# A change to a kernel

A Trainium2 kernel in raw Bass. Each change is traced through the code before it is run; then its result is given, and at the end why.

## The inputs

From the reference program:

~~~python
kernel_name = 'mk_xattn_ffn_d2_seqx_r8_260b86'
~~~

The reference program's inputs, by name, type and shape:

~~~text
x: float32 [4, 256, 256]
ctx_1024: float32 [4, 256, 128]
L0_xattn_in_proj_w: float32 [256, 128]
L0_xattn_conv_w: float32 [256, 4]
L0_xattn_conv_b: float32 [256]
L0_xattn_x_proj_w: float32 [40, 256]
L0_xattn_dt_proj_w: float32 [256, 8]
L0_xattn_dt_proj_b: float32 [256]
L0_xattn_A_log: float32 [256, 16]
L0_xattn_D: float32 [256]
L0_ffn_Wr: float32 [256, 8]
L0_ffn_Wg: float32 [8, 256, 176]
L0_ffn_Wu: float32 [8, 256, 176]
L0_ffn_Wd: float32 [8, 176, 256]
L0_ffn_Sg: float32 [256, 704]
L0_ffn_Su: float32 [256, 704]
L0_ffn_Sd: float32 [704, 256]
L0_ffn_Wsg: float32 [256, 1]
L1_xattn_Wq: float32 [256, 2048]
L1_xattn_Wk: float32 [128, 2048]
L1_xattn_Wv: float32 [128, 2048]
L1_xattn_Wo: float32 [2048, 256]
L1_xattn_gq: float32 [128]
L1_xattn_gk: float32 [128]
L1_ffn_Wg: float32 [16, 256]
L1_ffn_W1: float32 [16, 176, 256]
L1_ffn_W3: float32 [16, 176, 256]
L1_ffn_W2: float32 [16, 256, 176]
L1_ffn_Ws1: float32 [352, 256]
L1_ffn_Ws3: float32 [352, 256]
L1_ffn_Ws2: float32 [256, 352]
~~~

## The kernel

This version passes the check below. Parts that the changes do not touch are left out, as marked.

~~~python
from contextlib import ExitStack
import concourse.bass as bass
from concourse import mybir
P = 128
F32 = mybir.dt.float32
F32R = mybir.dt.float32r
BF16 = mybir.dt.bfloat16
ALU = mybir.AluOpType
ACT = mybir.ActivationFunctionType
AX_X = mybir.AxisListType.X
B, L, DM = 4, 256, 256
T = B * L
NT = T // P
KD = DM // P
HALF = T // 2
TPH = HALF // P
CD = 128
EPS = 1e-5
DI, DS, DC, DR = 256, 16, 4, 8
G = DI // P
LP = L + DC - 1
NBC = 2 * DS
FE = 176
H, HD = 16, 128
HP = 2
NPAIR = H // HP
PC_CONV, PC_CB, PC_DTB, PC_D, PC_A = 0, DC, DC + 1, DC + 2, DC + 3
PC_XP = PC_A + DS
PC_N = PC_XP + 3 * NBC + DR
# ... lines 30 to 45 left out
def keep_warm(pe, sh, n, count):
    for _ in range(count):
        pe.matmul(sh.bank(n), sh.zeros[:, 0:P], sh.zeros[:, :], start=True, stop=True, skip_group_check=True)
def product3(pe, out, a, b, first, last):
    pe.matmul(out, a[0], b[0], start=first, stop=False, skip_group_check=True)
    pe.matmul(out, a[0], b[1], start=False, stop=False, skip_group_check=True)
    return pe.matmul(out, a[1], b[0], start=False, stop=last, skip_group_check=True)
def mixer_block(nc, sh, d, after):
    with ExitStack() as ctx:
        def sb(name, shape, dt=F32):
            return ctx.enter_context(nc.sbuf_tensor("m_" + name, shape, dt))
        def sem(name):
# ... lines 58 to 67 stand in the diff
        mv = sb("mv", [P, NT, 2])
        vare = sb("vare", [P, NT])
        rstd = sb("rstd", [P, NT])
        nmr = sb("nmr", [P, NT])
        rows = sb("rows", [NBC, 2, HALF])
        bc_hi = sb("bc_hi", [3 * NBC, 2, HALF], BF16)
        bc_r = sb("bc_r", [3 * NBC, 2, HALF])
        bc3 = sb("bc3", [3 * NBC, 2, HALF], BF16)
        dt_lo = sb("dt_lo", [DR + 1, 2, HALF])
        an = sb("an", [P, G, DS])
        ae = sb("ae", [P, G, DS])
        dgd = sb("dgd", [P, G, P])
# ... lines 80 to 85 stand in the diff
        b_all = sb("b_all", [P, DS, HALF])
        dbu = sb("dbu", [P, DBU_RING, G, HALF])
        hst = sb("hst", [P, HST_RING, G * HALF])
# ... lines 89 to 96 stand in the diff
        pads, xin, conv_step, u_ready, bc_psum, pre, pre_kept = (
            sem(n) for n in ("pads", "xin", "conv_step", "u_ready", "bc_psum", "pre", "pre_kept"))
        dt_ready, rows_ready, bc_hi_s, bc_step = (
            sem(n) for n in ("dt_ready", "rows_ready", "bc_hi_done", "bc_step"))
        ln_step, ln_rstd, z_ready = (sem(n) for n in ("ln_step", "ln_rstd", "z_ready"))
        sp_abs, sp_exp, sp_ln, delta_step = (sem(n) for n in ("sp_abs", "sp_exp", "sp_ln", "delta_step"))
        a_exp, a_ready, dg_ready = (sem(n) for n in ("a_exp", "a_ready", "dg_ready"))
# ... lines 104 to 110 stand in the diff
        STEPS = 2 * DS
        def da_banks(k):
            return sh.banks(4 + 2 * (k % 2), 2)
        def pre_banks(h):
            return sh.banks(6 if h == 0 else 0, 2)
        def xz_bank(h):
            return bank(4 + h)
        C_BANK, Y = bank(0), sh.banks(2, 2)
        def turned_bank(b):
            return bank(4 + b)
# ... lines 121 to 130 stand in the diff
                    sp.dma_start(d["b_rows"][h], rows[0:DS, h, :]).then_inc(rows_out[h], 16)
                    sp.wait_ge(rows_out[h], 16)
                    for q in range(BQ):
                        part = slice(q * DS // BQ, (q + 1) * DS // BQ)
                        if h == 1:
                            sp.wait_ge(dbu_ready, (q + 1) * DS // BQ)
                        sp.dma_start(b_all[:, part, :],
                                     d["b_rows"][h:h + 1, part, :].to_broadcast([P, DS // BQ, HALF])).then_inc(b_in[q], 16)
            @block.tensor
# ... lines 140 to 153 stand in the diff
                def steps_in(h):
                    pe.wait_ge(dt_ready, h + 1)
                    for g in range(G):
                        mm = pe.matmul(pre_banks(h)[:, g * HALF:(g + 1) * HALF], w_dt[:, g * P:(g + 1) * P],
                                       dt_lo[:, h, :], start=True, stop=True)
                    mm.then_inc(pre, 1)
                def skip(h):
                    for g in range(G):
                        mm = pe.matmul(Y[:, g * HALF:(g + 1) * HALF], dgd[:, g, :], u[:, h, g, :],
                                       start=True, stop=False, skip_group_check=True)
                    return mm
                def c_rows(k):
                    pe.matmul(C_BANK, sel[:, k % DS, :], bc3[:, k // DS, :], start=True, stop=True).then_inc(c_psum, 1)
                def added(k):
                    pe.wait_ge(hc_ready, k + 1)
                    for g in range(G):
                        mm = pe.matmul(Y[:, g * HALF:(g + 1) * HALF], ident[:, :], hc[:, k % 2, g, :],
                                       start=False, stop=False, skip_group_check=True)
                    mm.then_inc(y_added, 1)
                def turned(b):
                    h = b // 2
                    for lc in range(2):
                        for g in range(G):
# ... lines 177 to 192 stand in the diff
                for k in range(STEPS):
                    if k + 1 == DS:
                        pe.wait_ge(bc_step, BC_ALL(1))
                    pe.wait_ge(hc_ready, k + 1)
                    if k + 1 < STEPS:
                        c_rows(k + 1)
                    if k == DS:
                        pe.wait_ge(y_kept, 1)
                        skip(1)
                    added(k)
                for b in range(B):
                    pe.wait_ge(yz_ready, b // 2 + 1)
                    turned(b)
            @block.scalar
            def _(act):
                act.dma_start(chan[:, :, :], d["chan"]).then_inc(chan_in, 16)
# ... lines 209 to 219 stand in the diff
                def b_and_c(h):
                    act.activation(rows[:, h, :], xz_bank(h)[0:NBC, :], ACT.Copy).then_inc(rows_ready, 1)
                    act.activation(bc_hi[:, h, :], xz_bank(h)[0:3 * NBC, :], ACT.Copy).then_inc(bc_hi_s, 1)
                    act.wait_ge(bc_hi_s, 2 * h + 1)
                    act.activation(bc3[0:NBC, h, :], bc_hi[0:NBC, h, :], ACT.Copy).then_inc(bc_hi_s, 1)
                def decays(k):
                    h, n = k // DS, k % DS
                    if k >= 2:
                        act.wait_ge(scanned, k - 1)
                    for g in range(G):
                        ins = act.activation(
                            da_banks(k)[:, g * HALF:(g + 1) * HALF].rearrange("p (b l) -> p b l", b=2)[:, :, 1:L],
                            delta[:, h, g, :].rearrange("p (b l) -> p b l", b=2)[:, :, 1:L], ACT.Exp,
                            scale=an[:, g, n:n + 1])
                    ins.then_inc(da_ready, 1)
                act.wait_ge(ctx_in[0], 32)
# ... lines 236 to 246 stand in the diff
                act.wait_ge(sp_abs, 1)
                act.activation(sp_e[:, 0, :], sp_e[:, 0, :], ACT.Exp, scale=-1.0).then_inc(sp_exp, 1)
                act.activation(ae[:, :, :], chan[:, :, PC_A:PC_A + DS], ACT.Exp).then_inc(a_exp, 1)
                low_rank(1)
                act.wait_ge(delta_step, SP_W(0))
                act.activation(delta[:, 0, :, :], sp_w[:, 0, :].rearrange("p (g t) -> p g t", g=G), ACT.Ln).then_inc(sp_ln, 1)
                b_and_c(1)
                act.wait_ge(pre, 2)
                act.activation(sp_x[:, :], pre_banks(1), ACT.Copy).then_inc(pre_kept, 1)
                act.wait_ge(a_ready, 1)
                act.wait_ge(pads, DA_ZERO)
                act.wait_ge(delta_step, DELTA(0))
                for k in range(STEPS):
# ... lines 260 to 272 stand in the diff
                        act.wait_ge(y_added, DS)
                        act.activation(y_first[:, :, :], Y.rearrange("p (g t) -> p g t", g=G), ACT.Copy).then_inc(y_kept, 1)
                act.preload_act_table_set("silu_and_others")
                act.wait_ge(ln_step, LN_SHIFT)
                for h in range(2):
                    for t in range(TPH * h, TPH * h + TPH):
                        ins = act.activation(zs[:, t, :], x[:, t, :], ACT.Silu, bias=nmr[:, t:t + 1], scale=rstd[:, t:t + 1])
                    ins.then_inc(z_ready, 1)
            @block.gpsimd
# ... lines 282 to 289 stand in the diff
                        pool.wait_ge(delta_step, DU(h))
                    if n % (DS // BQ) == 0:
                        pool.wait_ge(b_in[n * BQ // DS], 16 * h + 16)
                    if k >= DBU_RING:
# ... lines 294 to 328 stand in the diff
                    dve.wait_ge(sp_exp, h + 1)
                    dve.tensor_scalar(sp_w[:, h, :], sp_e[:, h, :], 1.0, None, ALU.add).then_inc(delta_step, 1)
                def t_part(h):
                    dve.wait_ge(delta_step, SP_W(h))
                    dve.scalar_tensor_tensor(sp_e[:, h, :], sp_w[:, h, :], -1.0, sp_e[:, h, :],
                                             ALU.add, ALU.subtract).then_inc(delta_step, 1)
                def r_part(h):
                    dve.wait_ge(delta_step, SP_T(h))
                    dve.scalar_tensor_tensor(sp_r[:, h, :], pre_banks(0) if h == 0 else sp_x[:, :], 0.0, sp_e[:, h, :],
                                             ALU.max, ALU.subtract).then_inc(delta_step, 1)
                def delta_part(h):
                    dve.wait_ge(delta_step, SP_R(h))
                    dve.wait_ge(sp_ln, h + 1)
                    v = delta[:, h, :, :].rearrange("p g t -> p (g t)")
# ... lines 343 to 349 stand in the diff
                    dve.wait_ge(dbu_ready, k + 1)
                    if k >= HST_RING:
                        dve.wait_ge(hc_ready, k - HST_RING + 1)
                    dve.tensor_tensor_scan(hst[:, k % HST_RING, :], da_banks(k), dbu[:, k % DBU_RING, :, :].rearrange("p g t -> p (g t)"),
                                           0.0, ALU.mult, ALU.add).then_inc(scanned, 1)
                def weighted(k):
                    dve.wait_ge(scanned, k + 1)
                    dve.wait_ge(c_psum, k + 1)
                    if k >= 2:
                        dve.wait_ge(y_added, k - 1)
                    dve.tensor_tensor(hc[:, k % 2, :, :], hst[:, k % HST_RING, :].rearrange("p (g t) -> p g t", g=G),
                                      C_BANK.unsqueeze(1).to_broadcast([P, G, HALF]), ALU.mult).then_inc(hc_ready, 1)
                def gated_out(h):
# ... lines 363 to 366 left out
                    dve.wait_ge(z_ready, h + 1)
                    for g in range(G):
                        y = y_first[:, g, :] if h == 0 else Y[:, g * HALF:(g + 1) * HALF]
                        z = zs[:, TPH * h:TPH * h + TPH, :].rearrange("p (b g) l -> p b g l", g=G)[:, :, g, :]
                        ins = dve.tensor_tensor(yz[:, g, h * HALF:(h + 1) * HALF].rearrange("p (b l) -> p b l", b=2),
                                                y.rearrange("p (b l) -> p b l", b=2), z, ALU.mult)
                    ins.then_inc(yz_ready, 1)
                def residual(b):
                    dve.wait_ge(yT, b + 1)
# ... lines 376 to 397 stand in the diff
                dve.wait_ge(a_exp, 1)
# ... lines 399 to 418 stand in the diff
                    residual(b)
                    if b == 1:
                        dve.wait_ge(x_new, 2)
                        norm_statistics(dve, sh, after, 0)
class NormSems:
    def __init__(self, sem, routed):
        self.step, self.var, self.rstd, self.normed, self.turned, self.hi, self.lo = (
            sem(n) for n in ("step", "var", "rstd", "normed", "turned", "hi", "lo"))
        if routed:
            self.full = sem("full")
def norm_statistics(dve, sh, s, h):
    tiles = range(h * TPH, (h + 1) * TPH)
    for t in tiles:
        dve.bn_stats(sh.st[:, t, :], sh.x[:, t, :]).then_inc(s.step, 1)
    for n, t in enumerate(tiles):
        dve.wait_ge(s.step, 2 * TPH * h + n + 1)
        dve.bn_aggr(sh.mv[:, t, :], sh.st[:, t, :]).then_inc(s.step, 1)
    dve.wait_ge(s.step, 2 * TPH * (h + 1))
    dve.tensor_scalar(sh.vare[:, h * TPH:(h + 1) * TPH], sh.mv[:, h * TPH:(h + 1) * TPH, 1], EPS, None,
                      ALU.add).then_inc(s.var, 1)
def norm_deviation(pool, sh, s, h):
    pool.wait_ge(s.var, h + 1)
    pool.tensor_tensor(sh.rstd[:, h * TPH:(h + 1) * TPH], sh.vare[:, h * TPH:(h + 1) * TPH],
                       sh.mhalf[:, 0:TPH], ALU.pow).then_inc(s.rstd, 1)
def norm_vector(dve, sh, s):
    norm_statistics(dve, sh, s, 1)
    for h in range(2):
        dve.wait_ge(s.rstd, h + 1)
        for t in range(h * TPH, (h + 1) * TPH):
            dve.tensor_scalar(sh.xn[:, t, :], sh.x[:, t, :], sh.mv[:, t, 0:1], sh.rstd[:, t:t + 1],
                              ALU.subtract, ALU.mult).then_inc(s.normed, 1)
def norm_tensor(pe, sh, s):
    keep_warm(pe, sh, 0, 12)
    for h in range(2):
        for k in range(KD):
            for t in range(h * TPH, (h + 1) * TPH):
                pe.wait_ge(s.normed, t + 1)
                mm = pe.transpose(sh.bank(4 + KD * h + k)[:, (t % TPH) * P:(t % TPH + 1) * P],
                                  sh.xn[:, t, k * P:(k + 1) * P], sh.ident[:, :])
            mm.then_inc(s.turned, 1)
def norm_scalar(act, sh, s, full=None):
    for h in range(2):
        tok = slice(h * HALF, (h + 1) * HALF)
        for k in range(KD):
            act.wait_ge(s.turned, KD * h + k + 1)
            act.activation(sh.xT_hi[:, k, tok], sh.bank(4 + KD * h + k), ACT.Copy).then_inc(s.hi, 1)
            if full is not None:
                act.activation(full[:, k, tok], sh.bank(4 + KD * h + k), ACT.Copy).then_inc(s.full, 1)
def norm_lo_vector(dve, sh, s, full=None):
    for h in range(2):
        tok = slice(h * HALF, (h + 1) * HALF)
        for k in range(KD):
            dve.wait_ge(s.hi if full is None else s.full, KD * h + k + 1)
            whole = sh.bank(4 + KD * h + k) if full is None else full[:, k, tok]
            dve.tensor_tensor(sh.xT_lo[:, k, tok], whole, sh.xT_hi[:, k, tok], ALU.subtract).then_inc(s.lo, 1)
# ... lines 474 to 476 left out
def moe_block(nc, sh, tag, s, after, weights, router, scratch, experts, shared, groups, gated, out):
# ... lines 478 to 483 left out
    with ExitStack() as ctx:
        def sb(name, shape, dt=F32):
            return ctx.enter_context(nc.sbuf_tensor(f"{tag}_{name}", shape, dt))
        def sem(name):
            return ctx.enter_context(nc.semaphore(f"{tag}_{name}"))
        bank, ident, x = sh.bank, sh.ident, sh.x
# ... lines 490 to 519 left out
        wr_in, logits, route, ex_ready, cw_ready, cT_psum, cT_ready, cT_out = (
            sem(n) for n in ("wr_in", "logits", "route", "ex_ready", "cw_ready", "cT_psum", "cT_ready", "cT_out"))
        raw_in = [sem(f"raw_in{i}") for i in range(2)]
        comb_in = [sem(f"comb_in{i}") for i in range(2)]
        gu_hi_s, gu_lo_s, dn_hi_s, dn_lo_s = (sem(n) for n in ("gu_hi_done", "gu_lo_done", "dn_hi_done", "dn_lo_done"))
        gate_ps, up_ps, silu_s, su_s, hid_s, h_hi_s, h_lo_s, down_s = (
            sem(n) for n in ("gate_ps", "up_ps", "silu_done", "su_done", "hid_done", "h_hi_done", "h_lo_done", "down_done"))
        shared_ready = sem("shared_ready")
        if gated:
            gw_ready, gate_logit = sem("gw_ready"), sem("gate_logit")
        x_back = sem("x_back")
        if out is not None:
            stored = sem("stored")
# ... lines 533 to 536 left out
        with nc.Block() as block:
            def broadcast(sp, c):
                sp.wait_ge(hid_s, 2 * (c - 2) + 2)
                for a, b, e in segments(c - SC):
                    sp.dma_start(comb[a:b, c % 2, :], scratch[e:e + 1, :].to_broadcast([b - a, T])).then_inc(comb_in[c % 2], 16)
            @block.sync
            def _(sp):
                sp.dma_start(wr[:, :, :], router).then_inc(wr_in, 16)
                for c in range(NC):
                    if c >= 2:
                        sp.wait_ge(dn_lo_s, c - 1)
                    sp.dma_start(raw[:, c % 2, :], weights[c]).then_inc(raw_in[c % 2], 16)
                    if c == 3:
                        sp.wait_ge(cT_ready, 1)
# ... lines 551 to 553 left out
                        sp.wait_ge(cT_out, 16 * NT)
                    if c >= SC:
                        broadcast(sp, c)
                if out is not None:
                    for q in range(NT // 2):
                        sp.wait_ge(x_back, q + 1)
                        sp.dma_start(out.rearrange("(t p) f -> p t f", p=P)[:, 2 * q:2 * q + 2, :],
                                     x[:, 2 * q:2 * q + 2, :]).then_inc(stored, 16)
                    sp.wait_ge(stored, 16 * (NT // 2))
            @block.tensor
            def _(pe):
                norm_tensor(pe, sh, s)
                def gate_up(j, slot, half):
                    tok = slice(half * HALF, (half + 1) * HALF)
                    for what, (dst, done) in enumerate(((gate_bank(half), gate_ps), (up_bank(half), up_ps))):
                        for k in range(KD):
                            w = slice((what * KD + k) * P, (what * KD + k + 1) * P)
                            mm = product3(pe, dst, (gu_hi[:, slot, w], gu_lo[:, slot, w]),
                                          (sh.xT_hi[:, k, tok], sh.xT_lo[:, k, tok]), k == 0, k == KD - 1)
                        mm.then_inc(done, 1)
                def down(slot, hslot, half, first=False):
                    for n in range(TPH):
                        t = half * TPH + n
                        tok = slice(n * P, (n + 1) * P)
                        mm = product3(pe, bank(t // 2)[:, (t % 2) * DM:(t % 2 + 1) * DM],
                                      (h_hi[:, hslot, tok], h_lo[:, hslot, tok]),
                                      (dn_hi[:, slot, :], dn_lo[:, slot, :]), first and t % 2 == 0, False)
                    mm.then_inc(down_s, 1)
# ... lines 582 to 586 left out
                if gated:
                    pe.wait_ge(gw_ready, 2)
                    for h in range(2):
                        tok = slice(h * HALF, (h + 1) * HALF)
                        for k in range(KD):
                            mm = product3(pe, bank(2 + h), (gw_hi[:, k, :], gw_lo[:, k, :]),
                                          (sh.xT_hi[:, k, tok], sh.xT_lo[:, k, tok]), k == 0, k == KD - 1)
                    mm.then_inc(gate_logit, 1)
                gate_up(1, 0, 1)
                pe.wait_ge(wr_in, 16)
                for t in range(NT):
                    pe.wait_ge(s.full, KD * (t // TPH + 1))
                    for k in range(KD):
                        mm = pe.matmul(bank(0)[:, t * experts:(t + 1) * experts], xT[:, k, t * P:(t + 1) * P],
                                       wr[:, k, 0:experts], start=(k == 0), stop=(k == KD - 1))
                mm.then_inc(logits, 1)
                def step(i, q):
# ... lines 604 to 610 left out
                    if first and q == 3:
                        pe.wait_ge(cw_ready, 1)
                        pe.transpose(gate_bank(1)[0:NT * experts, 0:P], cw[:, :, :].rearrange("p t e -> p (t e)"),
                                     ident[:, :]).then_inc(cT_psum, 1)
# ... lines 615 to 632 left out
            def _(act):
                act.wait_ge(raw_in[0], 16)
                act.activation(gu_hi[:, 0, :], raw[:, 0, 0:GU], ACT.Copy).then_inc(gu_hi_s, 1)
# ... lines 636 to 641 left out
                def chunk(c, par, pair, first=False, last=False):
                    for half in range(2):
# ... lines 644 to 650 left out
                        act.activation(sg[:, hs, :], gate_bank(half), ACT.Silu).then_inc(silu_s, 1)
# ... lines 652 to 810 left out
def attention_block(nc, sh, d, s, after):
    with ExitStack() as ctx:
        def sb(name, shape, dt=F32):
            return ctx.enter_context(nc.sbuf_tensor("a_" + name, shape, dt))
        def sem(name):
            return ctx.enter_context(nc.semaphore("a_" + name))
        bank, ident, x = sh.bank, sh.ident, sh.x
# ... lines 818 to 861 left out
        Q, K, V, QT, KT, OUT = (bank(n) for n in (2, 3, 4, 5, 6, 7))
        OT = V
# ... lines 864 to 866 left out
        with nc.Block() as block:
# ... lines 868 to 878 left out
            def _(pe):
                norm_tensor(pe, sh, s)
                def project(n, parts, banks=(Q, K, V)):
                    slot, b = (n // B) % 2, n % B
                    for which in parts:
                        dst = banks[which]
                        base, ks = ((0, KD), (KD, 1), (KD + 1, 1))[which]
                        for tile in range(2):
                            tok = slice(b * L + tile * P, b * L + (tile + 1) * P)
                            for k in range(ks):
                                a = (sh.xT_hi[:, k, tok], sh.xT_lo[:, k, tok]) if which == 0 else (sh.c_hi[:, tok], sh.c_lo[:, tok])
                                w = slice((base + k) * HP * HD, (base + k + 1) * HP * HD)
                                mm = product3(pe, dst[:, tile * HP * HD:(tile + 1) * HP * HD], a,
                                              (w_hi[:, slot, w], w_lo[:, slot, w]), k == 0, k == ks - 1)
                    return mm
                def heads_turned(n):
                    for which, dst in enumerate((QT, KT)):
                        for hh in range(HP):
                            for tile in range(2):
                                mm = pe.transpose(dst[:, hh * L + tile * P:hh * L + (tile + 1) * P],
# ... lines 899 to 901 left out
                def scores(t, n):
                    for hh in range(HP):
                        if not (isinstance(t, int) and t == 0):
                            pe.wait_ge(pT_lo_s, HP * t + (hh + 1 - HP))
                        for tile in range(2):
                            mm = pe.matmul(bank(hh)[:, tile * L:(tile + 1) * L],
# ... lines 908 to 910 left out
                def probabilities_turned(t, n):
                    for hh in range(HP):
                        pe.wait_ge(pn_s, HP * t + hh + 1)
                        for kt in range(2):
                            for tile in range(2):
                                mm = pe.transpose(bank(hh)[:, kt * L + tile * P:kt * L + (tile + 1) * P],
                                                  pn[:, n % 2, 2 * hh + tile, kt * P:(kt + 1) * P], ident[:, :])
                        mm.then_inc(pT_ps, 1)
                def values(n):
                    for hh in range(HP):
                        for kt in range(2):
                            f = slice((kt * HP + hh) * HD, (kt * HP + hh + 1) * HD)
                            tok = slice(kt * L, (kt + 1) * L)
                            mm = product3(pe, OT[:, hh * L:(hh + 1) * L], (v_hi[:, n % 4, f], v_lo[:, n % 4, f]),
                                          (pT_hi[:, n % 2, hh, tok], pT_lo[:, n % 2, hh, tok]), kt == 0, kt == 1)
                    mm.then_inc(o_ps, 1)
                def output(n):
                    slot = (n // B) % 2
                    for tile in range(2):
                        for hh in range(HP):
                            tok = slice(hh * L + tile * P, hh * L + (tile + 1) * P)
                            w = slice(hh * DM, (hh + 1) * DM)
                            mm = product3(pe, OUT[:, tile * DM:(tile + 1) * DM], (oT_hi[:, n % 2, tok], oT_lo[:, n % 2, tok]),
# ... lines 934 to 988 left out
            def _(act):
# ... lines 990 to 1011 left out
                def keys_turned(t, n):
                    act.activation(kT[:, n % 2, :], KT, ACT.Copy, scale=gg[:, :]).then_inc(kT_s, 1)
                def softmax(t, n, hh):
# ... lines 1015 to 1017 left out
                    for tile in range(2):
                        m = 2 * hh + tile
                        ins = act.activation(pe_[:, n % 2, m, :], bank(hh)[:, tile * L:(tile + 1) * L], ACT.Exp,
                                             bias=nmax[:, n % 2, m:m + 1], accum_out=rsum[:, n % 2, m:m + 1])
                    ins.then_inc(exp_s, 1)
                def probabilities(t, n):
                    if not (isinstance(t, int) and t < 2):
                        act.wait_ge(o_ps, t - 1)
                    for hh in range(HP):
                        act.wait_ge(pT_ps, HP * t + hh + 1)
                        act.activation(pT_hi[:, n % 2, hh, :], bank(hh), ACT.Copy).then_inc(pT_hi_s, 1)
                def values_out(t, n):
# ... lines 1030 to 1032 left out
                    act.activation(oT_hi[:, n % 2, :], OT, ACT.Copy).then_inc(oT_hi_s, 1)
# ... lines 1034 to 1040 left out
                def step(i, n):
# ... lines 1042 to 1062 left out
                    if n % B == 0:
# ... lines 1064 to 1067 left out
                        act.activation(w_hi[:, slot, :], raw[:, slot, 0:QKV], ACT.Copy).then_inc(w_hi_s, 1)
                    if n % B == 1:
                        if not (static and t < B):
                            act.wait_ge(out_ps, t - 1)
                        act.activation(o_hi[:, slot, :], raw[:, slot, QKV:WPAIR], ACT.Copy).then_inc(wo_hi_s, 1)
                steps(act, step)
            @block.gpsimd
            def _(pool):
                norm_deviation(pool, sh, s, 1)
                pool.wait_ge(w_hi_s, 1)
                pool.tensor_tensor(w_lo[:, 0, :], raw[:, 0, 0:QKV], w_hi[:, 0, :], ALU.subtract).then_inc(w_lo_s, 1)
                def weights_lo(count, slot):
                    pool.wait_ge(w_hi_s, count)
                    pool.tensor_tensor(w_lo[:, slot, :], raw[:, slot, 0:QKV], w_hi[:, slot, :], ALU.subtract).then_inc(w_lo_s, 1)
# ... lines 1082 to 1085 left out
                def values_lo(t, n):
                    pool.wait_ge(v_s, t + 1)
                    pool.tensor_tensor(v_lo[:, n % 4, :], v[:, n % 2, :], v_hi[:, n % 4, :], ALU.subtract).then_inc(v_lo_s, 1)
                def rms(t, n):
# ... lines 1090 to 1092 left out
                    pool.tensor_tensor(rr[:, n % 2, :], ss[:, n % 2, :], sh.eps[:, :], ALU.add).then_inc(mse_s, 1)
                    pool.wait_ge(mse_s, t + 1)
                    pool.tensor_tensor(rr[:, n % 2, :], rr[:, n % 2, :], sh.mhalf[:, 0:8], ALU.pow).then_inc(rr_s, 1)
# ... lines 1096 to 1113 left out
            def _(dve):
# ... lines 1115 to 1117 left out
                dve.scalar_tensor_tensor(gg[:, :], gq[:, :], HD ** -0.5, gk[:, :], ALU.mult, ALU.mult).then_inc(gg_ready, 1)
                def mean_squares(t, n):
# ... lines 1120 to 1122 left out
                    dve.tensor_reduce(ss[:, n % 2, :], sq[:, n % 2, :].rearrange("p (a f) -> p a f", f=HD), AX_X,
                                      ALU.add).then_inc(ms, 1)
                def normed(t, n):
# ... lines 1126 to 1128 left out
                    dve.tensor_tensor(qkn[:, n % 2, :].rearrange("p (a f) -> p a f", f=HD),
                                      qk_banks(t).rearrange("p (a f) -> p a f", f=HD),
                                      rr[:, n % 2, :].unsqueeze(2).to_broadcast([P, 8, HD]), ALU.mult).then_inc(qkn_s, 1)
# ... lines 1132 to 1147 left out
                def values_out(t, n):
                    dve.wait_ge(oT_hi_s, t + 1)
                    dve.tensor_tensor(oT_lo[:, n % 2, :], OT, oT_hi[:, n % 2, :], ALU.subtract).then_inc(oT_s, 1)
                def residual(t, n):
# ... lines 1152 to 1154 left out
                    dve.tensor_tensor(xs, xs, OUT, ALU.add).then_inc(out_s, 1)
# ... lines 1156 to 1189 left out
def build(nc, d, out, stages=4):
    with ExitStack() as ctx:
        sh = Shared()
        def sb(name, shape, dt=F32):
            return ctx.enter_context(nc.sbuf_tensor(name, shape, dt))
        psum = ctx.enter_context(nc.psum_tensor("psum", [P, 8, 512], F32))
        sh.bank = lambda n: psum[:, n, :]
        sh.banks = lambda n, k: psum[:, n:n + k, :].rearrange("p b n -> p (b n)")
        sh.x = sb("x", [P, NT, DM])
        sh.xn = sb("xn", [P, NT, DM])
        sh.ident = sb("ident", [P, P])
        sh.ctxT = sb("ctxT", [P, T])
        sh.c_hi = sb("c_hi", [P, T], F32R)
        sh.c_lo = sb("c_lo", [P, T], F32R)
        sh.mhalf = sb("mhalf", [P, 8])
        sh.eps = sb("eps", [P, 8])
        sh.zeros = sb("zeros", [P, HALF], BF16)
        sh.st = sb("st", [P, NT, 6])
        sh.mv = sb("mv", [P, NT, 2])
        sh.vare = sb("vare", [P, NT])
        sh.rstd = sb("rstd", [P, NT])
# ... lines 1211 to 1213 left out
        sh.xT_hi = sb("xT_hi", [P, KD, T], F32R)
        sh.xT_lo = sb("xT_lo", [P, KD, T], F32R)
# ... lines 1216 to 1221 left out
        if stages in (1, 3):
            stored = ctx.enter_context(nc.semaphore("stored"))
            with nc.Block() as block:
                @block.sync
                def _(sp):
                    sp.dma_start(out.rearrange("(t p) f -> p t f", p=P), sh.x[:, :, :]).then_inc(stored, 16)
                    sp.wait_ge(stored, 16)
def layout(a):
# ... lines 1230 to 1232 left out
    def channels(v):
        return v.reshape(G, P, -1).transpose(1, 0, 2)
    def moe(gate, up, down, n):
        gate, up = (w.reshape(KD, P, n, P).transpose(2, 1, 0, 3) for w in (gate, up))
        down = down.reshape(n, P, DM)
        return c(np.concatenate([gate.reshape(n, P, -1), up.reshape(n, P, -1), down], axis=2))
    def wide(w, shared):
        return np.concatenate([np.pad(shared, ((0, 0), (0, -shared.shape[1] % P))),
                               w.transpose(1, 0, 2).reshape(DM, -1)], axis=1)
    def tall(w, shared):
        return np.concatenate([np.pad(shared, ((0, -shared.shape[0] % P), (0, 0))), w.reshape(-1, DM)], axis=0)
    m = "L0_xattn_"
    f = "L0_ffn_"
    q = "L1_xattn_"
    e = "L1_ffn_"
    out = {
# ... lines 1249 to 1254 stand in the diff
            a[m + "A_log"]] + [a[m + "x_proj_w"][DR:].T] * 3 + [a[m + "x_proj_w"][:DR].T], axis=1))),
        "ident": np.eye(P, dtype=np.float32),
        "moe0": moe(wide(a[f + "Wg"], a[f + "Sg"]), wide(a[f + "Wu"], a[f + "Su"]),
                    tall(a[f + "Wd"], a[f + "Sd"]), chunks_of(8, 704)),
        "route0": c(np.concatenate([a[f + "Wr"], a[f + "Wsg"]], axis=1).reshape(KD, P, -1).transpose(1, 0, 2)),
        "moe1": moe(wide(a[e + "W1"].transpose(0, 2, 1), a[e + "Ws1"].T), wide(a[e + "W3"].transpose(0, 2, 1), a[e + "Ws3"].T),
                    tall(a[e + "W2"].transpose(0, 2, 1), a[e + "Ws2"].T), chunks_of(16, 352)),
        "route1": c(a[e + "Wg"].T.reshape(KD, P, -1).transpose(1, 0, 2)),
        "gq": a[q + "gq"].reshape(HD, 1),
        "gk": a[q + "gk"].reshape(HD, 1),
    }
    pair = [a[q + "Wq"].reshape(KD, P, NPAIR, HP * HD).transpose(2, 1, 0, 3).reshape(NPAIR, P, -1),
            a[q + "Wk"].reshape(P, NPAIR, HP * HD).transpose(1, 0, 2),
            a[q + "Wv"].reshape(P, NPAIR, HP * HD).transpose(1, 0, 2),
            a[q + "Wo"].reshape(NPAIR, HP, HD, DM).transpose(0, 2, 1, 3).reshape(NPAIR, HD, -1)]
    out["w_pair"] = c(np.concatenate(pair, axis=2))
    sel = np.zeros((3, NBC, DS, P), np.uint16)
    for r in range(DS):
        sel[:, DS + r, r, :] = 0x3F80
    out["sel"] = c(sel.reshape(3 * NBC, DS, P))
    return out
def program(nc, arrays, stages=4):
# ... lines 1277 to 1279 left out
    d["scratch0"] = nc.dram_tensor("scratch0", (8, T), F32).ap()
    d["scratch1"] = nc.dram_tensor("scratch1", (16, T), F32).ap()
    out = nc.dram_tensor("out", (T, DM), F32, kind="ExternalOutput").ap()
    build(nc, d, out, stages)
def kernel(**inputs):
# ... lines 1285 to 1290 left out
    return r.results[0]["out"].reshape(B, L, DM)
~~~

## The check

Each version is built for the chip and then run in the instruction-level simulator with its race detector on. The run must end, and the outputs must be finite and agree with the reference within bounds. A version can fail by a data race, a semaphore race, a deadlock, NaN or inf, wrong values, a read of memory that it has not written, or a refusal by the build. The simulator fills memory that was never written with NaN and refuses most reads of bytes that still belong to an earlier tile.

## Change 1, to the kernel above

~~~diff
--- before.py
+++ after.py
@@ -58,10 +58,13 @@
             return ctx.enter_context(nc.semaphore("m_" + name))
         x, ident, bank = sh.x, sh.ident, sh.bank
         w_in = sb("w_in", [P, DI])
+        taps_row = sb("taps_row", [1, G * DC * P])
+        ones = sb("ones", [1, P])
+        w_tap = sb("w_tap", [P, G, DC, P])
         chan = sb("chan", [P, G, PC_N])
         w_dt = sb("w_dt", [DR + 1, DI])
         sel = sb("sel", [3 * NBC, DS, P], BF16)
-        conv = sb("conv", [P, 2, G, HALF])
+        conv = sb("conv", [P, G, HALF])
         u = sb("u", [P, 2, G, HALF])
         zs = sb("zs", [P, NT, L])
         st = sb("st", [P, NT, 6])
@@ -80,6 +83,7 @@
         sp_x = sb("sp_x", [P, G * HALF])
         sp_e = sb("sp_e", [P, 2, G * HALF])
         sp_w = sb("sp_w", [P, 2, G * HALF])
+        sp_a = sb("sp_a", [P, G * HALF])
         sp_r = sb("sp_r", [P, 2, G * HALF])
         delta = sb("delta", [P, 2, G, HALF])
         du = sb("du", [P, 2, G, HALF])
@@ -89,8 +93,8 @@
         hc = sb("hc", [P, 2, G, HALF])
         y_first = sb("y_first", [P, G, HALF])
         yz = sb("yz", [P, G, T])
-        chan_in, dt_in, ident_in, x_in, sel_in = (
-            sem(n) for n in ("chan_in", "dt_in", "ident_in", "x_in", "sel_in"))
+        chan_in, dt_in, taps_in, x_in, sel_in = (
+            sem(n) for n in ("chan_in", "dt_in", "taps_in", "x_in", "sel_in"))
         ctx_in = [sem(f"ctx_in{h}") for h in range(2)]
         rows_out = [sem(f"rows_out{h}") for h in range(2)]
         b_in = [sem(f"b_in{q}") for q in range(BQ)]
@@ -104,7 +108,9 @@
         BC_R, BC_MID, BC_ALL = (lambda h, n=n: 3 * h + n for n in (1, 2, 3))
         SP_W, SP_T, SP_R, DELTA, DU = (lambda h, n=n: 5 * h + n for n in (1, 2, 3, 4, 5))
         LN_VAR, LN_SHIFT = 2 * NT + 1, 2 * NT + 2
-        PADS, DA_ZERO = 4, 6
+        PADS, DA_ZERO = 5, 7
+        XIN_BROADCAST, XIN_CONV, XIN_LATE = (1, 2), (3, 6), (4, 5)
+        U = ((1, 3), (2, 4))
         da_ready, dbu_ready, scanned, c_psum, hc_ready, y_added = (
             sem(n) for n in ("da_ready", "dbu_ready", "scanned", "c_psum", "hc_ready", "y_added"))
         y_kept, yz_ready, yT, x_new, c_hi_s = (sem(n) for n in ("y_kept", "yz_ready", "yT", "x_new", "c_hi_done"))
@@ -121,10 +127,11 @@
         with nc.Block() as block:
             @block.sync
             def _(sp):
+                sp.dma_start(taps_row[:, :], d["taps"]).then_inc(taps_in, 16)
                 sp.dma_start(w_in[:, :], d["w_in"]).then_inc(ctx_in[0], 16)
                 sp.dma_start(sh.ctxT[:, 0:HALF], d["ctxT"][:, 0:HALF]).then_inc(ctx_in[0], 16)
                 sp.dma_start(sh.ctxT[:, HALF:T], d["ctxT"][:, HALF:T]).then_inc(ctx_in[1], 16)
-                sp.dma_start(ident[:, :], d["ident"]).then_inc(ident_in, 16)
+                sp.dma_start(ident[:, :], d["ident"]).then_inc(sel_in, 16)
                 sp.dma_start(x[:, :, :], d["x"].rearrange("(t p) f -> p t f", p=P)).then_inc(x_in, 16)
                 for h in range(2):
                     sp.wait_ge(rows_ready, h + 1)
@@ -140,14 +147,22 @@
             def _(pe):
                 pe.wait_ge(pads, 1)
                 keep_warm(pe, sh, 7, 4)
-                for h in range(2):
-                    pe.wait_ge(ctx_in[h], 32 if h == 0 else 16)
-                    for g in range(G):
-                        pe.matmul(bank(2 * h + g), w_in[:, g * P:(g + 1) * P],
-                                  sh.ctxT[:, h * HALF:(h + 1) * HALF], start=True, stop=True).then_inc(xin, 1)
+                pe.wait_ge(pads, PADS)
+                pe.wait_ge(taps_in, 16)
+                for g in range(G):
+                    pe.matmul(bank(6 + g), ones[:, :], taps_row[:, g * DC * P:(g + 1) * DC * P], start=True, stop=True)\
+                        .then_inc(xin, 1)
+                def convolved(g):
+                    pe.wait_ge(conv_step, g + 1)
+                    src = sh.ctxT[:, 0:HALF].rearrange("p (b l) -> p b l", b=2)
+                    dst = bank(g).rearrange("p (b l) -> p b l", b=2)
+                    for late in range(DC):
+                        mm = pe.matmul(dst[:, :, late:L], w_tap[:, g, DC - 1 - late, :], src[:, :, 0:L - late],
+                                       start=(late == 0), stop=(late == DC - 1), skip_group_check=True)
+                    mm.then_inc(xin, 1)
                 def project(h):
                     for g in range(G):
-                        pe.wait_ge(u_ready, G * h + g + 1)
+                        pe.wait_ge(u_ready, U[h][g])
                         mm = pe.matmul(xz_bank(h)[0:3 * NBC + DR, :], chan[:, g, PC_XP:PC_N], u[:, h, g, :],
                                        start=(g == 0), stop=(g == G - 1))
                     mm.then_inc(bc_psum, 1)
@@ -177,16 +192,23 @@
                             mm = pe.transpose(turned_bank(b)[:, lc * DM + g * P:lc * DM + (g + 1) * P],
                                               yz[:, g, b * L + lc * P:b * L + (lc + 1) * P], ident[:, :])
                     mm.then_inc(yT, 1)
+                pe.wait_ge(ctx_in[0], 32)
+                convolved(0)
+                pe.wait_ge(ctx_in[1], 16)
+                for g in range(G):
+                    pe.matmul(bank(2 + g), w_in[:, g * P:(g + 1) * P], sh.ctxT[:, HALF:T], start=True, stop=True)\
+                        .then_inc(xin, 1)
+                convolved(1)
                 pe.wait_ge(chan_in, 16)
                 project(0)
                 pe.wait_ge(dt_in, 16)
                 steps_in(0)
                 project(1)
-                pe.wait_ge(conv_step, DC * 2 * G)
                 steps_in(1)
                 pe.wait_ge(dg_ready, 1)
+                pe.wait_ge(conv_step, G + DC * G)
                 skip(0)
-                pe.wait_ge(sel_in, 16)
+                pe.wait_ge(sel_in, 32)
                 pe.wait_ge(bc_step, BC_ALL(0))
                 pe.wait_ge(pre_kept, 1)
                 c_rows(0)
@@ -209,11 +231,14 @@
                 act.dma_start(w_dt[:, :], d["w_dt"]).then_inc(dt_in, 16)
                 act.dma_start(sel[:, :, :], d["sel"].bitcast(BF16)).then_inc(sel_in, 16)
                 act.preload_act_table_set("silu_and_others")
-                def gated(h):
-                    for g in range(G):
-                        act.wait_ge(conv_step, DC * (G * h + g + 1))
-                        act.activation(u[:, h, g, :], conv[:, h, g, :], ACT.Silu, bias=chan[:, g, PC_CB:PC_CB + 1])\
-                            .then_inc(u_ready, 1)
+                def gated(h, g):
+                    if h == 0:
+                        act.wait_ge(xin, XIN_CONV[g])
+                        v = bank(g)
+                    else:
+                        act.wait_ge(conv_step, G + DC * (g + 1))
+                        v = conv[:, g, :]
+                    act.activation(u[:, h, g, :], v, ACT.Silu, bias=chan[:, g, PC_CB:PC_CB + 1]).then_inc(u_ready, 1)
                 def low_rank(h):
                     act.wait_ge(bc_psum, h + 1)
                     act.activation(dt_lo[0:DR, h, :], xz_bank(h)[3 * NBC:3 * NBC + DR, :], ACT.Copy).then_inc(dt_ready, 1)
@@ -236,11 +261,13 @@
                 act.wait_ge(ctx_in[1], 16)
                 act.activation(sh.c_hi[:, :], sh.ctxT[:, :], ACT.Copy).then_inc(c_hi_s, 1)
                 act.wait_ge(chan_in, 16)
-                gated(0)
+                gated(0, 0)
+                gated(1, 0)
+                gated(0, 1)
                 act.wait_ge(pads, PADS)
                 low_rank(0)
+                gated(1, 1)
                 b_and_c(0)
-                gated(1)
                 act.preload_act_table_set("natural_log_exp_and_others")
                 act.wait_ge(pre, 1)
                 act.activation(sp_e[:, 0, :], pre_banks(0), ACT.Abs).then_inc(sp_abs, 1)
@@ -260,13 +287,23 @@
                     if k == DS:
                         act.wait_ge(delta_step, DELTA(1))
                     decays(k)
+                    if k == 1:
+                        act.wait_ge(bc_step, BC_R(1))
+                        act.activation(bc3[NBC:2 * NBC, 1, :], bc_r[NBC:2 * NBC, 1, :], ACT.Copy)
+                        act.activation(bc3[2 * NBC:3 * NBC, 1, :], bc_r[2 * NBC:3 * NBC, 1, :], ACT.Copy).then_inc(bc_step, 1)
                     if k == 3:
                         act.wait_ge(pre_kept, 1)
                         act.activation(sp_e[:, 1, :], sp_x[:, :], ACT.Abs).then_inc(sp_abs, 1)
                         act.wait_ge(sp_abs, 2)
                         act.activation(sp_e[:, 1, :], sp_e[:, 1, :], ACT.Exp, scale=-1.0).then_inc(sp_exp, 1)
+                    if k == 4:
+                        act.wait_ge(sp_exp, 2)
+                        act.activation(sp_w[:, 1, :], sp_e[:, 1, :], ACT.Identity, bias=1.0).then_inc(delta_step, 1)
+                        act.wait_ge(delta_step, SP_W(1))
+                        act.activation(sp_a[:, :], sp_w[:, 1, :], ACT.Identity, scale=-1.0, bias=1.0).then_inc(sp_exp, 1)
+                    if k == 5:
+                        act.activation(sp_x[:, :], sp_x[:, :], ACT.Relu).then_inc(sp_abs, 1)
                     if k == 6:
-                        act.wait_ge(delta_step, SP_W(1))
                         act.activation(delta[:, 1, :, :], sp_w[:, 1, :].rearrange("p (g t) -> p g t", g=G), ACT.Ln)\
                             .then_inc(sp_ln, 1)
                     if k == DS + 2:
@@ -282,8 +319,27 @@
             def _(pool):
                 pool.wait_ge(c_hi_s, 1)
                 pool.tensor_tensor(sh.c_lo[:, :], sh.ctxT[:, :], sh.c_hi[:, :], ALU.subtract)
-                pool.wait_ge(ln_step, LN_VAR)
-                pool.tensor_tensor(rstd[:, :], vare[:, :], sh.mhalf[:, 0:NT], ALU.pow).then_inc(ln_rstd, 1)
+                def c_low(h):
+                    pool.wait_ge(bc_step, BC_MID(h))
+                    pool.tensor_tensor(bc3[2 * NBC:3 * NBC, h, :], bc_r[2 * NBC:3 * NBC, h, :], bc3[2 * NBC:3 * NBC, h, :],
+                                       ALU.subtract).then_inc(bc_step, 1)
+                def t_part(h):
+                    pool.wait_ge(sp_exp, 3)
+                    pool.tensor_tensor(sp_e[:, h, :], sp_e[:, h, :], sp_a[:, :], ALU.add).then_inc(delta_step, 1)
+                def r_part(h):
+                    pool.wait_ge(delta_step, SP_T(h))
+                    pool.wait_ge(sp_abs, 3)
+                    pool.tensor_tensor(sp_r[:, h, :], sp_x[:, :], sp_e[:, h, :], ALU.add).then_inc(delta_step, 1)
+                def delta_part(h):
+                    pool.wait_ge(delta_step, SP_R(h))
+                    pool.wait_ge(sp_ln, h + 1)
+                    v = delta[:, h, :, :].rearrange("p g t -> p (g t)")
+                    pool.tensor_tensor(v, v, sp_r[:, h, :], ALU.add).then_inc(delta_step, 1)
+                def du_part(h):
+                    pool.wait_ge(delta_step, DELTA(h))
+                    pool.wait_ge(u_ready, U[h][1])
+                    pool.tensor_tensor(du[:, h, :, :], delta[:, h, :, :], u[:, h, :, :], ALU.mult).then_inc(delta_step, 1)
+                beside = {4: c_low, 6: t_part, 8: r_part, 10: delta_part, 12: du_part}
                 for k in range(STEPS):
                     h, n = k // DS, k % DS
                     if n == 0:
@@ -294,35 +350,46 @@
                         pool.wait_ge(scanned, k - DBU_RING + 1)
                     pool.tensor_tensor(dbu[:, k % DBU_RING, :, :], du[:, h, :, :],
                                        b_all[:, n:n + 1, :].to_broadcast([P, G, HALF]), ALU.mult).then_inc(dbu_ready, 1)
+                    if k == 2:
+                        pool.wait_ge(ln_step, LN_VAR)
+                        pool.tensor_tensor(rstd[:, :], vare[:, :], sh.mhalf[:, 0:NT], ALU.pow).then_inc(ln_rstd, 1)
+                    if k in beside:
+                        beside[k](1)
                 norm_deviation(pool, sh, after, 0)
             @block.vector
             def _(dve):
                 dve.memset(sh.zeros[:, :], 0.0).then_inc(pads, 1)
                 dve.memset(sh.mhalf[:, :], -0.5).then_inc(pads, 1)
                 dve.memset(sh.eps[:, :], EPS).then_inc(pads, 1)
+                dve.memset(ones[:, :], 1.0).then_inc(pads, 1)
                 dve.memset(dt_lo[:, :, :], 1.0).then_inc(pads, 1)
-                def taps(h):
+                def weighed_taps(g):
+                    dve.wait_ge(xin, XIN_BROADCAST[g])
+                    dve.tensor_tensor(w_tap[:, g, :, :], bank(6 + g).rearrange("p (j c) -> p j c", j=DC),
+                                      w_in[:, g * P:(g + 1) * P].unsqueeze(1).to_broadcast([P, DC, P]), ALU.mult)\
+                        .then_inc(conv_step, 1)
+                def taps():
                     for g in range(G):
-                        dve.wait_ge(xin, G * h + g + 1)
-                        src = bank(2 * h + g).rearrange("p (b l) -> p b l", b=2)
-                        out = conv[:, h, g, :].rearrange("p (b l) -> p b l", b=2)
+                        dve.wait_ge(xin, XIN_LATE[g])
+                        src = bank(2 + g).rearrange("p (b l) -> p b l", b=2)
+                        out = conv[:, g, :].rearrange("p (b l) -> p b l", b=2)
                         for n, j in enumerate(reversed(range(DC))):
                             w = chan[:, g, PC_CONV + j:PC_CONV + j + 1]
                             late = DC - 1 - j
                             if late == 0:
                                 dve.tensor_scalar(out, src, w, None, ALU.mult).then_inc(conv_step, 1)
                             else:
-                                dve.wait_ge(conv_step, DC * (G * h + g) + n)
+                                dve.wait_ge(conv_step, G + DC * g + n)
                                 dve.scalar_tensor_tensor(out[:, :, late:L], src[:, :, 0:L - late], w, out[:, :, late:L],
                                                          ALU.mult, ALU.add).then_inc(conv_step, 1)
-                def c_parts(h):
+                def c_rest(h):
                     dve.wait_ge(bc_hi_s, 2 * h + 1)
                     dve.tensor_tensor(bc_r[:, h, :], xz_bank(h)[0:3 * NBC, :], bc_hi[:, h, :], ALU.subtract).then_inc(bc_step, 1)
+                def c_parts(h):
                     dve.wait_ge(bc_step, BC_R(h))
                     dve.tensor_copy(bc3[NBC:2 * NBC, h, :], bc_r[NBC:2 * NBC, h, :])
                     dve.tensor_copy(bc3[2 * NBC:3 * NBC, h, :], bc_r[2 * NBC:3 * NBC, h, :]).then_inc(bc_step, 1)
                     dve.wait_ge(bc_step, BC_MID(h))
-                    dve.wait_ge(bc_hi_s, 2 * h + 2)
                     dve.tensor_tensor(bc3[2 * NBC:3 * NBC, h, :], bc_r[2 * NBC:3 * NBC, h, :], bc3[2 * NBC:3 * NBC, h, :],
                                       ALU.subtract).then_inc(bc_step, 1)
                 def w_part(h):
@@ -343,7 +410,7 @@
                     dve.tensor_tensor(v, v, sp_r[:, h, :], ALU.add).then_inc(delta_step, 1)
                 def du_part(h):
                     dve.wait_ge(delta_step, DELTA(h))
-                    dve.wait_ge(u_ready, G * (h + 1))
+                    dve.wait_ge(u_ready, U[h][1])
                     dve.tensor_tensor(du[:, h, :, :], delta[:, h, :, :], u[:, h, :, :], ALU.mult).then_inc(delta_step, 1)
                 def scan(k):
                     dve.wait_ge(da_ready, k + 1)
@@ -376,22 +443,20 @@
                     xs = x[:, 2 * b:2 * b + 2, :].rearrange("p t f -> p (t f)")
                     dve.tensor_tensor(xs, xs, turned_bank(b), ALU.add).then_inc(x_new, 1)
                 dve.wait_ge(pads, PADS)
+                dve.wait_ge(ctx_in[0], 32)
+                for g in range(G):
+                    weighed_taps(g)
                 dve.wait_ge(chan_in, 16)
-                taps(0)
-                taps(1)
-                dve.wait_ge(ident_in, 16)
+                taps()
+                dve.wait_ge(sel_in, 32)
                 for g in range(G):
                     ins = dve.tensor_scalar(dgd[:, g, :], ident[:, :], chan[:, g, PC_D:PC_D + 1], None, ALU.mult)
                 ins.then_inc(dg_ready, 1)
+                c_rest(0)
                 c_parts(0)
                 dve.wait_ge(x_in, 16)
-                for t in range(NT):
+                for t in range(TPH):
                     dve.bn_stats(st[:, t, :], x[:, t, :]).then_inc(ln_step, 1)
-                for t in range(NT):
-                    dve.wait_ge(ln_step, t + 1)
-                    dve.bn_aggr(mv[:, t, :], st[:, t, :]).then_inc(ln_step, 1)
-                dve.wait_ge(ln_step, 2 * NT)
-                dve.tensor_scalar(vare[:, :], mv[:, :, 1], EPS, None, ALU.add).then_inc(ln_step, 1)
                 w_part(0)
                 t_part(0)
                 r_part(0)
@@ -399,20 +464,26 @@
                 dve.tensor_scalar(an[:, :, :], ae[:, :, :], -1.0, None, ALU.mult).then_inc(a_ready, 1)
                 delta_part(0)
                 du_part(0)
-                c_parts(1)
+                c_rest(1)
+                dve.wait_ge(pre_kept, 1)
                 for k in range(2):
                     v = da_banks(k).rearrange("p (s l) -> p s l", l=L)
                     dve.memset(v[:, :, 0:1], 0.0).then_inc(pads, 1)
-                dve.wait_ge(ln_rstd, 1)
-                dve.scalar_tensor_tensor(nmr[:, :], mv[:, :, 0], -1.0, rstd[:, :], ALU.mult, ALU.mult).then_inc(ln_step, 1)
-                beside = {5: w_part, 6: t_part, 7: r_part, 9: delta_part, 10: du_part}
+                for t in range(TPH, NT):
+                    dve.bn_stats(st[:, t, :], x[:, t, :]).then_inc(ln_step, 1)
+                for t in range(NT):
+                    dve.wait_ge(ln_step, t + 1)
+                    dve.bn_aggr(mv[:, t, :], st[:, t, :]).then_inc(ln_step, 1)
+                dve.wait_ge(ln_step, 2 * NT)
+                dve.tensor_scalar(vare[:, :], mv[:, :, 1], EPS, None, ALU.add).then_inc(ln_step, 1)
                 scan(0)
                 for k in range(STEPS):
                     if k + 1 < STEPS:
                         scan(k + 1)
                     weighted(k)
-                    if k in beside:
-                        beside[k](1)
+                    if k == 8:
+                        dve.wait_ge(ln_rstd, 1)
+                        dve.scalar_tensor_tensor(nmr[:, :], mv[:, :, 0], -1.0, rstd[:, :], ALU.mult, ALU.mult).then_inc(ln_step, 1)
                 for h in range(2):
                     gated_out(h)
                 for b in range(B):
@@ -1249,6 +1320,7 @@
         "ctxT": c(a["ctx_1024"].reshape(T, CD).T),
         "x": c(a["x"].reshape(T, DM)),
         "w_in": c(a[m + "in_proj_w"].T),
+        "taps": c(a[m + "conv_w"].reshape(G, P, DC).transpose(0, 2, 1).reshape(1, -1)),
         "w_dt": c(np.concatenate([a[m + "dt_proj_w"].T, a[m + "dt_proj_b"][None, :]], axis=0)),
         "chan": c(channels(np.concatenate([
             a[m + "conv_w"], a[m + "conv_b"][:, None], a[m + "dt_proj_b"][:, None], a[m + "D"][:, None],
~~~

### Trace

1. Hunks in order.
   - Buffers: `taps_row`, `ones`, `w_tap` and `sp_a` are added, and `conv` loses its half dimension.
   - Semaphores: `ident_in` becomes `taps_in`. `PADS, DA_ZERO = 5, 7`, with new tables `XIN_*` and `U`.
   - SP: loads `taps`. The ident DMA now counts on `sel_in`.
   - PE: taps are broadcast to banks 6 and 7, half 0 is convolved into banks 0 and 1, and half 1 is projected into banks 2 and 3. Waits are edited.
   - ACT: `gated(h, g)` is reordered, and work is added at k = 1, 3, 4, 5, 6.
   - Pool: `rstd` moves to k = 2. `c_low`, `t_part`, `r_part`, `delta_part` and `du_part` are added.
   - DVE: `ones` memset, `weighed_taps`, half-1 `taps`, split C parts, split statistics, and a later `nmr`.
   - Host: a `taps` array is added.

2. `pads`: DVE increments for zeros 1, mhalf 2, eps 3, ones 4, dt_lo 5, then the two decay memsets give 6 and 7. PE waits for 5 before reading `ones`, and ACT waits for 7 before `decays(0)`. The constants agree.

3. `xin` is incremented by PE only: broadcasts 1 and 2, `convolved(0)` 3, late matmuls 4 and 5, `convolved(1)` 6. This matches `(1, 2), (3, 6), (4, 5)`. `conv_step` is incremented by DVE only: 1 and 2 from `weighed_taps`, then 3..6 for g=0 and 7..10 for g=1. The inner wait at g=1, n=1 is 2+4+1=7, the first tap of that group. `gated(1, g)` waits for 6 and 10, which are right.

4. Is the convolution the same function? The host array is (G, DC, P) flattened, so bank 6+g holds tap[j, c] at column j*128+c on every partition (K=1 with ones). `w_tap[k, g, j, c]` is tap times w_in[k, g*P+c]. For late=3, j=0 is used with `src[:, :, 0:253]` into `dst[:, :, 3:256]`, per batch, so nothing crosses batches. `start=(late == 0)` covers all 512 columns, and the later three matmuls add where the bits are set, as the Trainium skill's PSUM page describes for matmuls without first_mm. The values agree. `taps_row` is guarded by `taps_in` 16, and `w_in` on DVE by `ctx_in[0]` 32. The `w_tap` operand is PSUM times SBUF on VectorE, a single PSUM input, which is legal.

5. Can this stage lock up? DVE weighs both groups before waiting for `chan_in`. PE needs conv_step 1, then `ctx_in[1]`, issues xin 4 and 5, then needs conv_step 2. ACT `gated(1, 0)` needs conv_step 6, which needs xin 4. `gated(0, 1)` needs xin 6. No cycle arises. `u_ready` runs (0,0)=1, (1,0)=2, (0,1)=3, (1,1)=4, which is exactly `U`. ACT `low_rank(0)` stands before `gated(1, 1)` but needs only `project(0)`, which waits for 1 and 3.

6. The removed `pe.wait_ge(conv_step, DC * 2 * G)` guarded banks 0 and 1 before `steps_in(1)`. Those banks are now read by ACT `gated(0, g)`, and `project` has already waited for u_ready 3. Banks 2 and 3 are read by DVE taps; `skip(0)` comes after `pe.wait_ge(conv_step, G + DC * G)`, which is 10. Banks 6 and 7 were read by `weighed_taps`; `steps_in(0)` follows `project(0)`, itself after conv_step 2. `c_rows(0)` takes bank 0 after `pre_kept`. No bank is shared at once.

7. `dve.wait_ge(bc_hi_s, 2 * h + 2)` vanished. It carried ACT's write of `bc3[0:NBC, h]` to PE through bc_step. Is that write still ordered? PE waits `pre_kept` 1 before `c_rows(0)`, and that increment sits on an ACT instruction after both `b_and_c(0)` and `b_and_c(1)`. The Trainium skill's PSUM page calls ScalarE's queue strict FIFO with engine-attached increments firing on completion, so both halves are covered.

8. `bc_step`: h=0 gives 1, 2, 3 on DVE, and `c_rest(1)` gives 4. ACT at k=1 waits for 4 and gives 5; Pool at k=4 waits for 5 and gives 6; PE waits for 6 before `c_rows(16)`. Every increment by another engine follows a wait for the previous count. Partition starts are 32 and 64, all SBUF, legal for Pool.

9. Softplus of half 1. `sp_w` = e+1 gives delta_step 6. Could that come before the 5 of `du_part(0)`? `decays(4)` waits scanned 3, hence dbu, hence Pool's DU(0)=5, so no. `sp_a` = 1-w gives sp_exp 3. Pool `t_part` forms e+(1-w), the negative of the old t, and gives 7. Relu in place on `sp_x` gives sp_abs 3 after Abs was awaited by sp_abs 2. `r_part` forms relu(x)+(-t), the same value with the sign consistent, giving 8. `delta_part` waits for 8 and sp_ln 2, giving 9. `du_part` gives 10, and Pool waits for DU(1)=10 at k=16. ACT's Ln at k=6 reads `sp_w` after the k=4 wait. Pool's in-place write to `sp_e` follows sp_exp 3, after ACT's last read.

10. Does Pool stall the scan in a ring? At k=6 it waits for ACT k=4, which needs scanned 3. At k=10 it waits for ACT k=6, which needs scanned 5. Both come from dbu tiles already produced. At k=2 it waits for ln_step 17, which DVE issues before `scan(0)`. DVE's wait for `ln_rstd` at k=8 needs Pool's k=2 only. No cycle.

11. `ln_step`: 4 stats, 4 more, 8 aggregations to 16, `vare` 17, `nmr` 18, the last awaited by ACT as LN_SHIFT. DVE memsets of banks 4 to 7 follow `dve.wait_ge(pre_kept, 1)`, so ACT's reads of banks 4 to 7 are over; DVE's own `c_rest(1)` and `r_part(0)` precede them in order.

12. `sel_in` is fed by two DMAs, and both readers wait for 32, the full total, so partial counts cannot pass. `dgd` and `ident` are covered. ACT `Identity` takes `bias=1.0`; the ScalarE page allows immediates, while the builder's handling of that float is unprinted.

13. Space: +4096 `taps_row`, +512 `ones`, +4096 `w_tap`, -4096 `conv`, +4096 `sp_a`, net +8704 bytes per partition. Printed mixer tensors without rings come to about 148000 bytes, and shared ones before `xT_hi` about 30600. The ring sizes, and whether the mixer runs before `xT_hi` is allocated (lines 1211 to 1213), are left out, so the total cannot be formed. This remains the main open risk.

14. Weighing: every moved count matches and every reused bank has a wait. The riskiest new access is PE's read of `bc3[0:NBC]` without the dropped wait, closed by `pe.wait_ge(pre_kept, 1)`. The forecast is a pass, with refusal for SBUF space as the residual risk.

Verdict before the run: it passes the check (chance of passing: 80 in 100).

### Result

The version failed with a data race.

~~~text
RaceCondition: Single-core race (core 0)
WRITE(psum) without proper synchronization with prior op READ(psum) which is DVE instruction #32, but this WRITE is only synchronized with DVE instructions through #30.
Prior Instruction I-624 : DVE TensorTensor wait:S[m_bc_hi_done]>=3 out=[dt.float32@m_bc_r_set+512:[[1024, 96], [1, 512]]] in=[dt.float32@psum_set+2560:[[4096, 96], [1, 512]], dt.bfloat16@m_bc_hi_set+512:[[1024, 96], [1, 512]]] op=AluOpType.subtract  update:S[m_bc_step]++1
Current Instruction I-626 : DVE Memset wait:S[m_pre_kept]>=1 out=[dt.float32@psum_set+2048:[[4096, 128], [256, 4]]] mode=Const constant=0  update:S[m_pads]++1
~~~

## Trying a fix

The message sets DVE's Memset of the decay columns, which waits only for m_pre_kept>=1, against DVE's own earlier subtract, instruction #32, which updates m_bc_step. The memset is synchronized with DVE only through #30. Float offset 2560 is bank 5, `xz_bank(1)`, read by `c_rest(1)`. Offset 2048 with four columns 256 apart covers banks 4 and 5, `da_banks(0)`. `pre_kept` orders ACT's reads, not this DVE read. The old `c_parts(1)` waited for `BC_R(1)` after the subtract; change 1 split it, gave the rest to ACT and Pool, and so dropped that wait. Queue order alone does not complete the read. A repair needs a DVE wait for bc_step 3*1+1 = 4 before the memsets. Banks 6 and 7 are already covered by the `SP_R(0)` wait.

~~~diff
--- before.py
+++ after.py
@@ -466,4 +466,5 @@
                 du_part(0)
                 c_rest(1)
+                dve.wait_ge(bc_step, BC_R(1))
                 dve.wait_ge(pre_kept, 1)
                 for k in range(2):
~~~

Count 4 comes from `c_rest(1)` itself, so the wait puts both memsets after its read and needs no later instruction. ACT's increment to 5 follows ACT's own wait for 4, so it is ordered after every increment counted here and races with nothing. No buffer or count changes, and no cycle appears. The remaining risk is a second fault behind the first, in the half-1 work on ACT and Pool or in left-out lines; the printed counts agree, so a pass is likely. Chance of passing: 86 in 100.

The patched version failed with a data race.

~~~text
RaceCondition: Serialization hazard (Pool instruction with Q7 core 4 reading SBUF partitions 64-79 then Pool instruction with Q7 core 0 reading SBUF partitions 64-79): the earlier instruction is Pool instruction #12 and engine Pool is only synchronized with Pool instructions through #8 when the current instruction issues; two Q7 cores both reading, or both writing, the same 16 SBUF partitions at the same time can corrupt data and hang the Pool engine (seen on trn2 hardware). Make the Pool engine wait for the earlier instruction's completion before it issues the current one.
Earlier instruction:
I-487 :  PL TensorTensor wait:S[m_scanned]>=2 out=[dt.float32@m_dbu_set+1024:[[3072, 128], [1, 1024]]] in=[dt.float32@m_du_set:[[2048, 128], [1, 1024]], dt.float32@m_b_all_set+2048:[[8192, 128], [0, 2], [1, 512]]] op=AluOpType.mult  update:S[m_dbu_ready]++1
Current instruction:
[cut]
~~~

### A second try, on top of the first

The first race is gone; its patch held, and one that it hid now shows. The new message is cut before its current instruction. The earlier one, Pool #12, waits for scanned>=2 and writes dbu slot 1, so it is k = 4: 4 - 3 + 1 = 2. In it core 4 serves partitions 64-79. Change 1 then runs `c_low(1)` on `bc3[2 * NBC:3 * NBC]`, which starts at partition 64, so core 0 serves those partitions. Its wait for `BC_MID(1)` orders ACT, not Pool. The same slip follows: the dbu product of k = 5 may start beside `c_low(1)`. A repair needs Pool waits on both sides: dbu_ready 5 before, bc_step 6 after. Every other printed mixer Pool operation starts at partition 0.

~~~diff
--- before.py
+++ after.py
@@ -321,7 +321,9 @@
                 pool.tensor_tensor(sh.c_lo[:, :], sh.ctxT[:, :], sh.c_hi[:, :], ALU.subtract)
                 def c_low(h):
+                    pool.wait_ge(dbu_ready, k + 1)
                     pool.wait_ge(bc_step, BC_MID(h))
                     pool.tensor_tensor(bc3[2 * NBC:3 * NBC, h, :], bc_r[2 * NBC:3 * NBC, h, :], bc3[2 * NBC:3 * NBC, h, :],
                                        ALU.subtract).then_inc(bc_step, 1)
+                    pool.wait_ge(bc_step, BC_ALL(h))
                 def t_part(h):
                     pool.wait_ge(sp_exp, 3)
~~~

At the call `k` is 4, so the first wait is for 5, the count that the product of k = 4 brings, and the last is for 6, which `c_low(1)` itself brings. Both counts come from Pool's own issued instructions, so no cycle arises, and the changed core mapping is fenced on both sides. A third fault in the later softplus steps or a value error could still show; their counts were traced and agree. Chance of passing: 87 in 100.

The patched version passed the check.

The pass confirms the set of waits, on the simulator; it was not run on a chip. No run tested `pool.wait_ge(bc_step, BC_ALL(h))` alone; the rule for changed core mappings calls for it. The patch cures both faults and leaves C's low part on Pool. It gives up the overlap of Pool's Q7 cores on both sides of `c_low(1)`. The printed code shows no further place to mend.

## Why change 1 failed

The deciding rule comes from the first message: program order on DVE does not order a write after its own earlier read; a wait that follows from that read's completion, or an explicit drain, must. Before the change the `BC_MID` wait in `c_parts(1)` gave this order too. What a chip would do is unclear: the measured same-engine case is a stale read after a write.

That hazard is real on trn2. This subtraction ran on DVE before the change.

The trace in hindsight. Step 11 failed: "DVE's own `c_rest(1)` and `r_part(0)` precede them in order." It took issue order on the engine as completion order. That was harmless for `r_part(0)` only because a later DVE wait covers it. Step 14 repeated the error with "every reused bank has a wait". Step 1 also misread a detail without effect on the result: the ACT work at k = 3 is unchanged, and at k = 6 only a wait was removed.

Step 8 closed `c_low` with "legal for Pool" and looked no further than whether the partition start is allowed. It did not compare that start with those of the neighbouring `dbu` instructions. The run after the first try reported this as a second fault, and the patched version waits on both sides of it.

Step 13 named space as the main open risk; the version built and reached the simulator. Its net of 8704 bytes recounts correctly.

To carry over. When a helper is split and part of it moves to another engine, list the waits that left the old engine and check that each later write to a bank or buffer which that engine read still follows a wait or an explicit drain that implies the last read has completed, even when reader and writer share the engine.
